# A change to a kernel

A Trainium2 kernel in Tile for eight cores. Each change is traced through the code before it is run; then its result is given, and at the end why.

## The inputs

From the reference program:

~~~python
kernel_name = 'mk_sandwich_d1_jaxref_r8_5be1b3'
~~~

The reference program's inputs, by name, type and shape, before any split over the cores:

~~~text
L0_attn_hidden_states: bfloat16 [2, 2048, 256]
L0_attn_ln_w: bfloat16 [256]
L0_attn_ln_b: bfloat16 [256]
L0_attn_W_in: bfloat16 [256, 1288]
L0_attn_dt_bias: bfloat16 [8]
L0_attn_A_log: bfloat16 [8]
L0_attn_D: bfloat16 [8]
L0_attn_norm_w: bfloat16 [512]
L0_attn_W_out: bfloat16 [512, 256]
L0_attn_fc1_w: bfloat16 [256, 1024]
L0_attn_fc1_b: bfloat16 [1024]
L0_attn_fc2_w: bfloat16 [1024, 256]
L0_attn_fc2_b: bfloat16 [256]
L0_ffn_gate_w: bfloat16 [8, 256]
L0_ffn_w1: bfloat16 [8, 176, 256]
L0_ffn_w2: bfloat16 [8, 176, 256]
L0_ffn_w3: bfloat16 [8, 256, 176]
L0_ffn_sw1: bfloat16 [352, 256]
L0_ffn_sw2: bfloat16 [352, 256]
L0_ffn_sw3: bfloat16 [256, 352]
~~~

## The kernel

This version passes the check below.

~~~python
import numpy as np
import ml_dtypes
import concourse.bass as bass
import concourse.tile as tile
from concourse import mybir
F32 = mybir.dt.float32
BF = mybir.dt.bfloat16
U32 = mybir.dt.uint32
ALU = mybir.AluOpType
ACT = mybir.ActivationFunctionType
AX = mybir.AxisListType
GROUPS = [list(range(8))]
EPS = 1e-5
A8 = ("core_a", "core_b", "hbm")
def input_shard_spec():
    return {
        "L0_attn_hidden_states": ("core_a", ("core_b", "hbm"), None),
        "L0_ffn_w1": (A8, None, None),
        "L0_ffn_w2": (A8, None, None),
        "L0_ffn_w3": (None, A8, None),
        "L0_ffn_sw1": (A8, None),
        "L0_ffn_sw2": (A8, None),
        "L0_ffn_sw3": (A8, None),
    }
def _consts():
    k = np.arange(128)
    ident = np.eye(128)
    ones = np.ones((128, 128))
    maskneg = np.where(k[:, None] > k[None, :], -30000.0, 0.0)
    sel_c = np.zeros((128, 8))
    sel_n = np.zeros((128, 8))
    for r in range(24):
        sel_c[r, r % 8] = 1.0
        sel_n[24 + r, r % 8] = 1.0
    sel_e = np.zeros((128, 4, 2, 64))
    for i in range(4):
        for gg in range(2):
            sel_e[:, i, gg, :] = sel_c[:, gg * 4 + i][:, None]
    cb = np.concatenate([ident, ones, sel_c, sel_n, sel_e.reshape(128, 512), maskneg], axis=1).astype(ml_dtypes.bfloat16)
    tri_u = (k[:, None] <= k[None, :]).astype(np.float32)
    tri_s = (k[:, None] > k[None, :]).astype(np.float32)
    cf = np.concatenate([tri_u, tri_s, np.ones((128, 128), np.float32)], axis=1).astype(np.float32)
    tab = np.zeros((8, 128, 6), np.float32)
    for me in range(8):
        for j in range(3):
            tab[me, :, j] = 1.0 if j < me % 4 else 0.0
            tab[me, :, 3 + j] = 0.0 if j < me % 4 else 1.0
    return cb, cf, tab
def kernel(tc, ins, outs):
    nc = tc.nc
    g = {k[3:].replace("attn_", "").replace("ffn_", ""): v for k, v in ins.items()}
    out = outs[0]
    cb_np, cf_np, tab_np = _consts()
    cb_d = nc.inline_tensor(cb_np, name="cb_d")
    cf_d = nc.inline_tensor(cf_np, name="cf_d")
    tab_d = nc.inline_tensor(tab_np, name="tab_d")
    ENG = mybir.EngineType
    def mm(o, l, r, start, stop):
        return nc.tensor.matmul(o, lhsT=l, rhs=r, start=start, stop=stop)
    def drain(*gens):
        gens = [(iter(x[0]), x[1]) if isinstance(x, tuple) else (iter(x), 1) for x in gens]
        while gens:
            for x in list(gens):
                for _ in range(x[1]):
                    if next(x[0], "end") == "end":
                        gens.remove(x)
                        break
    V, S, P = nc.vector, nc.scalar, nc.gpsimd
    with tc.sbuf_pool(name="w", bufs=1) as wp, tc.sbuf_pool(name="a", bufs=1) as ap, \
            tc.sbuf_pool(name="r", bufs=3) as rp, tc.psum_pool(name="ps", bufs=6) as pp, \
            tc.psum_pool(name="pacc", bufs=2) as pap, \
            tc.manual_schedule(engines={ENG.PE, ENG.Activation, ENG.DVE, ENG.Pool}):
        def ps(shape, dt=F32):
            return pp.tile(shape, dt, name="ps", tag="ps")
        def acc():
            return pap.tile([128, 2, 256], F32, name="acc", tag="acc")
        S.preload_act_table_set("natural_log_exp_and_others")
        x = ap.tile([128, 4, 256], BF, name="x")
        nc.sync.dma_start(out=x[:], in_=g["hidden_states"].rearrange("b (c p) d -> p (b c) d", p=128))
        cb = wp.tile([128, 912], BF, name="cb")
        nc.scalar.dma_start(out=cb[:], in_=cb_d[:, :])
        wv = g["W_in"].rearrange("(k p) n -> p k n", p=128)
        lnv = wp.tile([4, 128], BF, name="lnv")
        nc.sync.dma_start(out=lnv[0:2, :], in_=g["ln_w"].rearrange("(k p) -> k p", p=128))
        nc.sync.dma_start(out=lnv[2:4, :], in_=g["ln_b"].rearrange("(k p) -> k p", p=128))
        win = wp.tile([128, 2, 776], BF, name="win")
        nc.sync.dma_start(out=win[:], in_=wv[:, :, 512:1288])
        rowt = wp.tile([1, 280], BF, name="rowt")
        nc.sync.dma_start(out=rowt[0:1, 0:8], in_=g["dt_bias"][:].unsqueeze(0))
        nc.sync.dma_start(out=rowt[0:1, 8:16], in_=g["A_log"][:].unsqueeze(0))
        cf = wp.tile([128, 384], F32, name="cf")
        nc.sync.dma_start(out=cf[:], in_=cf_d[:, :])
        w3r = wp.tile([32, 8, 220], BF, name="w3r")
        nc.sync.dma_start(out=w3r[:, :, 0:176], in_=g["w3"].rearrange("e c i -> c e i"))
        nc.sync.dma_start(out=w3r[:, :, 176:220], in_=g["sw3"].rearrange("c (r j) -> c r j", r=8))
        wr = wp.tile([110, 2, 2, 256], BF, name="wr")
        for m, (wn, sn) in enumerate((("w1", "sw1"), ("w2", "sw2"))):
            nc.sync.dma_start(out=wr[:, m, 0, :], in_=g[wn][0, 0:110, :])
            nc.sync.dma_start(out=wr[0:66, m, 1, :], in_=g[wn][0, 110:176, :])
            nc.sync.dma_start(out=wr[66:110, m, 1, :], in_=g[sn][:, :])
        wzr = wp.tile([128, 2, 512], BF, name="wzr")
        nc.sync.dma_start(out=wzr[:], in_=wv[:, :, 0:512])
        nc.sync.dma_start(out=rowt[0:1, 16:24], in_=g["D"][:].unsqueeze(0))
        nc.sync.dma_start(out=rowt[0:1, 24:280], in_=g["fc2_b"][:].unsqueeze(0))
        vec = wp.tile([12, 128], BF, name="vec")
        nc.sync.dma_start(out=vec[0:8, :], in_=g["fc1_b"].rearrange("(k p) -> k p", p=128))
        nw = g["norm_w"].rearrange("(g i p) -> i g p", g=2, i=4)
        nc.sync.dma_start(out=vec[8:12, :].rearrange("i (g p) -> i g p", g=2), in_=nw)
        gwr = wp.tile([8, 256], BF, name="gwr")
        nc.sync.dma_start(out=gwr[:], in_=g["gate_w"][:, :])
        fc1 = wp.tile([128, 2, 1024], BF, name="fc1")
        nc.sync.dma_start(out=fc1[:], in_=g["fc1_w"].rearrange("(k p) n -> p k n", p=128))
        tab = wp.tile([128, 6], F32, name="tab")
        pid = nc.sync.partition_id()
        nc.sync.dma_start(out=tab[:], in_=tab_d[bass.ds(pid, 1), :, :].rearrange("o p f -> p (o f)"))
        fc2 = wp.tile([128, 8, 256], BF, name="fc2")
        nc.sync.dma_start(out=fc2[:], in_=g["fc2_w"].rearrange("(k p) n -> p k n", p=128))
        wo = wp.tile([128, 4, 256], BF, name="wo")
        for gg in range(2):
            nc.sync.dma_start(out=wo[64 * gg:64 * gg + 64, :, :],
                              in_=g["W_out"].rearrange("(g i p) n -> g p i n", g=2, i=4)[gg])
        ident = cb[:, 0:128]
        ones_bf = cb[:, 128:256]
        sel_c = cb[:, 256:264]
        sel_n = cb[:, 264:272]
        sel_e = cb[:, 272:784].rearrange("p (i q) -> p i q", i=4)
        maskneg = cb[:, 784:912]
        tri_u, tri_s, ones_f = cf[:, 0:128], cf[:, 128:256], cf[:, 256:384]
        wm = wp.tile([128, 512], BF, name="wm")
        V.memset(wm[:], 0.0)
        wps0 = ps([128, 512])
        for _ in range(9):
            mm(wps0[:], wm[:, 0:128], wm[:], True, True)
        epst = wp.tile([128, 2], F32, name="epst")
        P.memset(epst[:, 0:1], EPS)
        P.memset(epst[:, 1:2], EPS * EPS)
        mhalf = wp.tile([128, 2], F32, name="mhalf")
        P.memset(mhalf[:], -0.5)
        spl = ap.tile([128, 4, 128], BF, name="spl")
        P.memset(spl[:], 0.0)
        btz = ap.tile([128, 2, 512], BF, name="btz")
        V.memset(btz[:], 0.0)
        wsend = wp.tile([128, 16, 88], BF, name="wsend")
        P.memset(wsend[:, 12:16, :], 0.0)
        w3p = wp.tile([32, 14, 8, 16], BF, name="w3p")
        P.memset(w3p[:, 13], 0.0)
        iot = wp.tile([128, 8], F32, name="iot")
        P.iota(iot[:], pattern=[[1, 8]], base=0, channel_multiplier=0, allow_small_or_imprecise_dtypes=True)
        sbd = ap.tile([128, 4, 4, 128], BF, name="sbd")
        P.memset(sbd[:], 0.0)
        lcw = ap.tile([128, 3, 4], F32, name="lcw")
        P.memset(lcw[:], 1.0)
        def pw(dst):
            P.tensor_tensor(out=dst, in0=dst, in1=mhalf[:, 0:dst.shape[-1]], op=ALU.pow)
        vpid = V.partition_id()
        base = (vpid // 4) * 4
        st = ap.tile([128, 4, 6], F32, name="st0")
        mv = ap.tile([128, 4, 2], F32, name="mv0")
        rs = ap.tile([128, 4, 3], F32, name="rs0")
        xh = ap.tile([128, 4, 256], BF, name="xh")
        hsT = ap.tile([128, 2, 512], BF, name="hsT")
        vps = ps([128, 16], BF)
        nc.tensor.transpose(vps[:, 0:4], lnv[:], cb[0:4, 0:4])
        vecs = wp.tile([128, 16], F32, name="vecs")
        for a in range(2):
            cs = slice(2 * a, 2 * a + 2)
            for c in (2 * a, 2 * a + 1):
                V.bn_stats(out=st[:, c, :], in_=x[:, c, :])
            for c in (2 * a, 2 * a + 1):
                V.bn_aggr(out=mv[:, c, :], in_=st[:, c, :])
            S.activation(out=rs[:, cs, 1], in_=mv[:, cs, 1], func=ACT.Ln, scale=1.0 + EPS, bias=epst[:, 1:2])
            S.activation(out=rs[:, cs, 1], in_=rs[:, cs, 1], func=ACT.Exp, scale=-0.5)
        V.tensor_copy(out=vecs[:, 0:4], in_=vps[:, 0:4])
        tps = [ps([128, 512], BF) for _ in range(2)]
        for a in range(2):
            for c in (2 * a, 2 * a + 1):
                V.tensor_scalar(out=xh[:, c, :], in0=x[:, c, :], scalar1=mv[:, c, 0:1], scalar2=rs[:, c, 1:2],
                                op0=ALU.subtract, op1=ALU.mult)
        for a in range(2):
            for c in (2 * a, 2 * a + 1):
                for k in range(2):
                    nc.tensor.transpose(tps[a][:, k * 256 + (c % 2) * 128:k * 256 + (c % 2) * 128 + 128], xh[:, c, k * 128:(k + 1) * 128], ident)
            ta = slice(a * 256, a * 256 + 256)
            V.tensor_scalar(out=hsT[:, 0, ta], in0=tps[a][:, 0:256], scalar1=vecs[:, 0:1], scalar2=vecs[:, 2:3],
                            op0=ALU.mult, op1=ALU.add)
            V.tensor_scalar(out=hsT[:, 1, ta], in0=tps[a][:, 256:512], scalar1=vecs[:, 1:2], scalar2=vecs[:, 3:4],
                            op0=ALU.mult, op1=ALU.add)
        wc = wp.tile([128, 2, 4, 2, 64], BF, name="wc")
        wz = wp.tile([128, 2, 4, 2, 64], BF, name="wz")
        for k in range(2):
            P.tensor_copy(out=wc[:, k], in_=win[:, k, 256:768].rearrange("p (g i n) -> p i g n", g=2, i=4))
        P.tensor_copy(out=w3p[:, 0:13], in_=w3r[:, :, 0:208].rearrange("c e (b j) -> c b e j", j=16))
        P.tensor_copy(out=w3p[:, 13, :, 0:12], in_=w3r[:, :, 208:220])
        rps = ps([128, 40])
        mm(rps[:, 0:8], ones_bf[0:1, :], rowt[:, 8:16], True, True)
        negA = wp.tile([128, 8], F32, name="negA")
        S.activation(out=negA[:], in_=rps[:, 0:8], func=ACT.Exp)
        S.activation(out=rs[:, :, 0], in_=mv[:, :, 1], func=ACT.Ln, bias=epst[:, 0:1])
        S.activation(out=rs[:, :, 0], in_=rs[:, :, 0], func=ACT.Exp, scale=-0.5)
        s1 = ap.tile([128, 4, 256], F32, name="s1")
        def res0(c):
            P.tensor_scalar(out=s1[:, c, :], in0=x[:, c, :], scalar1=mv[:, c, 0:1], scalar2=rs[:, c, 0:1],
                            op0=ALU.subtract, op1=ALU.mult)
        res0(0)
        res0(1)
        dtps = ps([128, 4, 8])
        mm(dtps[:], ones_bf[0:1, :], rowt[:, 0:8].unsqueeze(1).to_broadcast([1, 4, 8]), True, False)
        for c in range(4):
            for k in range(2):
                mm(dtps[:, c, :], hsT[:, k, c * 128:(c + 1) * 128], win[:, k, 768:776], False, c == 3 and k == 1)
        dts = ap.tile([128, 8, 32], F32, name="dts")
        def d4(i):
            return dts[:, i, :].rearrange("p (c h) -> p c h", c=4)
        xt = ap.tile([128, 4, 256], BF, name="xt")
        dv, dn, du, dw, dl, dd, da, dln = range(8)
        def gen_dt():
            V.tensor_copy(out=d4(dv), in_=dtps[:])
            V.scalar_tensor_tensor(out=dts[:, dn, :], in0=dts[:, dv, :], scalar=-1.0, in1=dts[:, dv, :], op0=ALU.mult, op1=ALU.min)
            S.activation(out=dts[:, du, :], in_=dts[:, dn, :], func=ACT.Exp)
            yield
            S.activation(out=dts[:, dl, :], in_=dts[:, du, :], func=ACT.Ln, bias=1.0)
            V.tensor_scalar(out=dts[:, dw, :], in0=dts[:, du, :], scalar1=1.0, scalar2=-1.0, op0=ALU.add, op1=ALU.add)
            V.tensor_sub(out=dts[:, dw, :], in0=dts[:, du, :], in1=dts[:, dw, :])
            yield
            V.tensor_add(out=dts[:, dw, :], in0=dts[:, dw, :], in1=dts[:, dl, :])
            V.scalar_tensor_tensor(out=dts[:, dd, :], in0=dts[:, dv, :], scalar=0.0, in1=dts[:, dw, :], op0=ALU.max, op1=ALU.add)
            V.scalar_tensor_tensor(out=d4(da), in0=d4(dd), scalar=-1.0, in1=negA[:].unsqueeze(1).to_broadcast([128, 4, 8]), op0=ALU.mult, op1=ALU.mult)
            V.tensor_scalar(out=dts[:, dn, :], in0=dts[:, dd, :], scalar1=2.0 ** -60, scalar2=None, op0=ALU.max)
            V.tensor_scalar(out=dts[:, da, :], in0=dts[:, da, :], scalar1=-110.0, scalar2=None, op0=ALU.max)
            S.activation(out=dts[:, dln, :], in_=dts[:, dn, :], func=ACT.Ln)
            yield
            V.tensor_tensor(out=dts[:, dln, :], in0=dts[:, dln, :], in1=dts[:, dv, :], op=ALU.min)
        CT = ap.tile([128, 4, 512], BF, name="CT")
        def gen_proj():
            for c in range(4):
                tp = ps([128, 256])
                for k in range(2):
                    mm(tp[:], hsT[:, k, c * 128:(c + 1) * 128], win[:, k, 0:256], k == 0, k == 1)
                S.copy(out=xt[:, c, :], in_=tp[:])
                yield
        drain(gen_dt(), gen_proj())
        cps_ = {}
        def ctp(i):
            cps_[i] = ps([128, 512])
            for k in range(2):
                mm(cps_[i][:], wc[:, k, i].rearrange("p g n -> p (g n)"), hsT[:, k, :], k == 0, k == 1)
        def cte(i):
            S.copy(out=CT[:, i, :], in_=cps_[i][:])
        bp = ps([128, 512])
        for k in range(2):
            mm(bp[:], win[:, k, 128:256], hsT[:, k, :], k == 0, k == 1)
        for gg in range(2):
            S.copy(out=btz[64 * gg:64 * gg + 64, gg, :], in_=bp[64 * gg:64 * gg + 64, :])
        ctp(0)
        ctp(1)
        cps = ps([128, 3, 32])
        mm(cps[:, 0, :], tri_u, dts[:, da, :], True, True)
        mm(cps[:, 1, :], tri_s, dts[:, da, :], True, True)
        mm(cps[:, 2, :], ones_f, dts[:, da, :], True, True)
        ctp(2)
        ctp(3)
        wps = ps([128, 4, 220], BF)
        for m in range(2):
            for k in range(2):
                for hh in range(2):
                    nc.tensor.transpose(wps[:, m * 2 + k, hh * 110:hh * 110 + 110], wr[:, m, hh, k * 128:k * 128 + 128],
                                        cb[0:110, 0:110])
        cq = ap.tile([128, 2, 4, 8], F32, name="cq")
        cqf = cq[:].rearrange("p q c h -> p (q c h)")
        wst = ap.tile([128, 32], F32, name="wst")
        V.tensor_tensor(out=wst[:], in0=cps[:, 1, :], in1=dts[:, dln, :], op=ALU.add)
        S.activation(out=wst[:], in_=wst[:], func=ACT.Exp)
        V.tensor_copy(out=cq[:, 0, :, :], in_=cps[:, 0, :].rearrange("p (c h) -> p c h", c=4))
        V.tensor_tensor(out=cq[:, 1, :, :], in0=d4(dln), in1=cps[:, 0, :].rearrange("p (c h) -> p c h", c=4), op=ALU.subtract)
        totg = ap.tile([128, 4, 4], F32, name="totg")
        for gg in range(2):
            V.tensor_copy(out=totg[64 * gg:64 * gg + 64, :, :],
                          in_=cps[64 * gg:64 * gg + 64, 2, :].rearrange("p (c h) -> p c h", c=4)[:, :, gg * 4:gg * 4 + 4])
        edec = ap.tile([128, 4, 4], F32, name="edec")
        S.activation(out=edec[:], in_=totg[:], func=ACT.Exp)
        for i in range(4):
            cte(i)
        msg = ap.tile([128, 260], F32, name="msg")
        spv = spl[:, :, 0:48].rearrange("p c (q j h) -> p j q c h", q=2, j=3)
        rem = ap.tile([128, 2, 4, 8], F32, name="rem")
        V.tensor_copy(out=spv[:, 0], in_=cq[:])
        V.tensor_sub(out=rem[:], in0=cq[:], in1=spv[:, 0])
        V.tensor_sub(out=spv[:, 1], in0=cq[:], in1=spv[:, 0])
        V.tensor_sub(out=spv[:, 2], in0=rem[:], in1=spv[:, 1])
        stp = ps([128, 512], BF)
        for c in range(4):
            nc.tensor.transpose(stp[:, c * 128:(c + 1) * 128], spl[:, c, :], ident)
        T = ap.tile([128, 512], BF, name="T")
        V.tensor_copy(out=T[:], in_=stp[:])
        xw = ap.tile([128, 4, 8, 64], BF, name="xw")
        for c in range(4):
            (V if c == 1 else P).tensor_tensor(
                out=xw[:, c].rearrange("p (g i) q -> p g i q", g=2),
                in0=xt[:, c, 0:128].rearrange("p (g q) -> p g q", g=2).unsqueeze(2).to_broadcast([128, 2, 4, 64]),
                in1=wst[:, c * 8:c * 8 + 8].rearrange("p (g i) -> p g i", g=2).unsqueeze(3).to_broadcast([128, 2, 4, 64]),
                op=ALU.mult)
        epre = ap.tile([128, 4, 4], F32, name="epre")
        V.tensor_copy(out=epre[:, 0, :], in_=edec[:, 0, :])
        for c in range(1, 4):
            V.tensor_mul(out=epre[:, c, :] if c < 3 else msg[:, 256:260], in0=epre[:, c - 1, :], in1=edec[:, c, :])
        TS = ap.tile([128, 3, 4, 64], F32, name="TS")
        tmpS = ap.tile([128, 4, 64], F32, name="tmpS")
        def gen_st():
            for c in range(4):
                sp = ps([128, 4, 64])
                for gg in range(2):
                    mm(sp[64 * gg:64 * gg + 64], xt[:, c, 128 + gg * 64:192 + gg * 64], xw[:, c, gg * 4:gg * 4 + 4, :], True, True)
                dst = TS[:, c] if c < 3 else msg[:, 0:256].rearrange("p (i q) -> p i q", i=4)
                if c == 0:
                    V.tensor_copy(out=dst, in_=sp[:])
                else:
                    V.tensor_tensor(out=dst, in0=tmpS[:], in1=sp[:], op=ALU.add)
                if c < 3:
                    V.tensor_tensor(out=tmpS[:], in0=TS[:, c], in1=edec[:, c + 1, :].unsqueeze(2).to_broadcast([128, 4, 64]), op=ALU.mult)
                yield
        M = ap.tile([128, 4, 2, 512], BF, name="M")
        def gen_M(crange):
            for c in crange:
                tcs = slice(c * 128, c * 128 + 128)
                for gg in range(2):
                    dp = ps([128, 4, 128])
                    mm(dp[:], ident, maskneg.unsqueeze(1).to_broadcast([128, 4, 128]), True, False)
                    mm(dp[:], T[:, tcs], sel_n[:, gg * 4:gg * 4 + 4].unsqueeze(2).to_broadcast([128, 4, 128]), False, False)
                    for i in range(4):
                        mm(dp[:, i, :], sel_c[:, gg * 4 + i:gg * 4 + i + 1].to_broadcast([128, 128]), T[:, tcs], False, i == 3)
                    L = rp.tile([128, 4, 128], BF, name="L")
                    S.activation(out=L[:], in_=dp[:], func=ACT.Exp)
                    gp = ps([128, 4, 128])
                    mm(gp[:], btz[:, gg, tcs], CT[:, :, tcs], True, True)
                    V.tensor_tensor(out=M[:, c, gg, :].rearrange("p (i t) -> p i t", i=4), in0=gp[:], in1=L[:], op=ALU.mult)
                    yield
        CE = ap.tile([128, 4, 512], BF, name="CE")
        def gen_CE():
            for i in range(4):
                ep = ps([128, 512])
                mm(ep[:], sel_e[:, i, :], T[:], True, True)
                E_ = rp.tile([128, 512], BF, name="E_")
                S.activation(out=E_[:], in_=ep[:], func=ACT.Exp)
                V.tensor_tensor(out=CE[:, i, :], in0=CT[:, i, :], in1=E_[:], op=ALU.mult)
                yield
        W = wp.tile([128, 8, 1408], BF, name="W")
        gwT = wp.tile([128, 2, 8], BF, name="gwT")
        Dd = wp.tile([128, 8, 128], BF, name="Dd")
        rowb = wp.tile([128, 264], F32, name="rowb")
        def gen_W():
            wsu = wsend[:, :, 0:56].rearrange("p j (q b) -> p q j b", q=4)
            for q in range(4):
                S.copy(out=wsu[:, q, :, 0:13], in_=wps[:, q, 0:208].rearrange("p (b j) -> p j b", j=16))
                if q % 2:
                    yield
            S.copy(out=wsu[:, :, 0:12, 13], in_=wps[:, :, 208:220])
            w3ps = ps([128, 14, 32], BF)
            for b in range(14):
                nc.tensor.transpose(w3ps[:, b, :], w3p[:, b].rearrange("c e j -> c (e j)"), cb[0:32, 0:32])
            S.copy(out=wsend[:, 0:14, 56:88], in_=w3ps[:])
            yield
            gps = ps([128, 2, 8], BF)
            for k in range(2):
                nc.tensor.transpose(gps[:, k, :], gwr[:, k * 128:k * 128 + 128], cb[0:8, 0:8])
            S.copy(out=gwT[:], in_=gps[:])
            yield
        res0(2)
        res0(3)
        for k in range(2):
            P.tensor_copy(out=wz[:, k], in_=wzr[:, k].rearrange("p (g i n) -> p i g n", g=2, i=4))
        smsg = ap.tile([128, 8, 260], F32, name="smsg")
        prod = ap.tile([128, 3, 4, 64], F32, name="prod")
        Siv = ap.tile([128, 4, 64], F32, name="Si")
        def gen_si():
            eg = smsg[:, bass.ds(base, 3), 256:260]
            gf = ap.tile([128, 3, 4], F32, name="gf")
            u_, v_ = (tab[:, 3 * q:3 * q + 3].unsqueeze(2).to_broadcast([128, 3, 4]) for q in range(2))
            V.tensor_tensor(out=gf[:], in0=eg, in1=u_, op=ALU.mult)
            V.tensor_tensor(out=gf[:], in0=gf[:], in1=v_, op=ALU.add)
            V.tensor_tensor(out=lcw[:, 0], in0=gf[:, 1], in1=gf[:, 2], op=ALU.mult)
            V.tensor_copy(out=lcw[:, 1], in_=gf[:, 2])
            V.tensor_tensor(out=lcw[:], in0=lcw[:], in1=u_, op=ALU.mult)
            V.tensor_tensor(out=prod[:], in0=smsg[:, bass.ds(base, 3), 0:256].rearrange("p j (i q) -> p j i q", i=4),
                            in1=lcw[:].unsqueeze(3).to_broadcast([128, 3, 4, 64]), op=ALU.mult)
            V.tensor_add(out=prod[:, 0], in0=prod[:, 0], in1=prod[:, 1])
            V.tensor_add(out=Siv[:], in0=prod[:, 0], in1=prod[:, 2])
            yield
            for c in range(4):
                eng = V if c < 2 else P
                if c == 0:
                    for gg in range(2):
                        hs_ = slice(64 * gg, 64 * gg + 64)
                        V.tensor_copy(out=sbd[hs_, 0, :, gg * 64:gg * 64 + 64], in_=Siv[hs_])
                else:
                    t2 = rp.tile([128, 4, 64], F32, name="t2")
                    eng.tensor_tensor(out=t2[:], in0=Siv[:], in1=epre[:, c - 1, :].unsqueeze(2).to_broadcast([128, 4, 64]), op=ALU.mult)
                    for gg in range(2):
                        hs_ = slice(64 * gg, 64 * gg + 64)
                        eng.tensor_tensor(out=sbd[hs_, c, :, gg * 64:gg * 64 + 64], in0=t2[hs_], in1=TS[hs_, c - 1], op=ALU.add)
            yield
        gM, gC, gS, gW = gen_M((0, 1)), gen_CE(), gen_st(), gen_W()
        for u in range(4):
            next(gM)
            if u == 0:
                next(gS)
                next(gS)
            elif u < 3:
                next(gS)
            if u == 3:
                next(gC)
                next(gC)
            next(gW, None)
            if u == 1:
                rb = ps([128, 264])
                mm(rb[:], ones_bf[0:1, :], rowt[:, 16:280], True, True)
                V.tensor_copy(out=rowb[:], in_=rb[:])
                vps2 = ps([128, 12], BF)
                nc.tensor.transpose(vps2[:], vec[:], cb[0:12, 0:12])
                V.tensor_copy(out=vecs[:, 4:16], in_=vps2[:])
                for i in range(4):
                    V.tensor_scalar(out=wo[:, i, :], in0=wo[:, i, :], scalar1=vecs[:, 12 + i:13 + i], scalar2=None, op0=ALU.mult)
                P.tensor_tensor(out=Dd[:], in0=ident.unsqueeze(1).to_broadcast([128, 8, 128]),
                                in1=rowb[:, 0:8].unsqueeze(2).to_broadcast([128, 8, 128]), op=ALU.mult)
                P.tensor_tensor(out=s1[:], in0=s1[:], in1=rowb[:, 8:264].unsqueeze(1).to_broadcast([128, 4, 256]), op=ALU.add)
            if u == 2:
                with tc.collective(replica_groups=GROUPS, shared_outs=[smsg[:]], sems=1, stream="st") as cc:
                    (recv,) = cc.sems
                    cc.remote_dma_broadcast_einops(smsg[:], msg[:], remote_sem=recv, repeat="R p f -> S p R f")
                    cc.wait_inc(recv, 16, acquire=[smsg[:]])
        next(gC)
        next(gC)
        drain(gM, gC, gW)
        with tc.collective(replica_groups=GROUPS, shared_outs=[W[:]], sems=1, stream="w") as cc:
            (recv,) = cc.sems
            cc.remote_dma_broadcast_einops(W[:], wsend[:].rearrange("p j f -> p (j f)"), remote_sem=recv, repeat="R p f -> S p R f")
            cc.wait_inc(recv, 16, acquire=[W[:]])
        S.preload_act_table_set("gelu_apprx_tanh_and_others")
        gsi = gen_si()
        zs = ap.tile([128, 4, 512], BF, name="zs")
        def gen_z():
            for i in range(4):
                zp = ps([128, 512])
                for k in range(2):
                    mm(zp[:], wz[:, k, i].rearrange("p g n -> p (g n)"), hsT[:, k, :], k == 0, k == 1)
                th = rp.tile([128, 512], F32, name="th")
                S.activation(out=th[:], in_=zp[:], func=ACT.Tanh, scale=0.5)
                V.scalar_tensor_tensor(out=zs[:, i, :], in0=th[:], scalar=1.0, in1=zp[:], op0=ALU.add, op1=ALU.mult)
                yield
        hT = ap.tile([128, 8, 512], BF, name="hT")
        yg = ap.tile([128, 4, 512], BF, name="yg")
        sq = ap.tile([128, 4, 512], BF, name="sq")
        rq = ap.tile([128, 4], F32, name="rq")
        x1 = ap.tile([128, 4, 256], F32, name="x1")
        mr = ap.tile([128, 4], F32, name="mr")
        mr2 = ap.tile([128, 4], F32, name="mr2")
        xn1 = ap.tile([128, 4, 256], BF, name="xn1")
        xT = ap.tile([128, 2, 512], BF, name="xT")
        st_ = [ap.tile([128, 4, 6], F32, name=f"st{n}") for n in (1, 2, 3)]
        mv_ = [ap.tile([128, 4, 2], F32, name=f"mv{n}") for n in (1, 2, 3)]
        r_ = [ap.tile([128, 4], F32, name=f"r{n}") for n in (1, 2, 3)]
        cB = ap.tile([128, 512], BF, name="cB")
        def half(t):
            return slice(t * 256, t * 256 + 256), range(2 * t, 2 * t + 2), slice(2 * t, 2 * t + 2)
        def gen_fc1(t):
            ts, cr, cs = half(t)
            for j in range(8):
                hp = ps([128, 256])
                for k in range(2):
                    mm(hp[:], fc1[:, k, j * 128:j * 128 + 128], hsT[:, k, ts], k == 0, k == 1)
                S.activation(out=hT[:, j, ts], in_=hp[:], func=ACT.Gelu_apprx_tanh, bias=vecs[:, 4 + j:5 + j])
                yield
        def gen_fc2(t):
            ts, cr, cs = half(t)
            macc = acc()
            for j in range(8):
                for c in range(2):
                    mm(macc[:, c, :], hT[:, j, t * 256 + c * 128:t * 256 + c * 128 + 128], fc2[:, j, :], j == 0 and c == 0, j == 7 and c == 1)
                if j % 2:
                    yield
            V.tensor_tensor(out=s1[:, cs, :], in0=s1[:, cs, :], in1=macc[:], op=ALU.add)
        yps = {}
        def y_mm(t):
            ts, cr, cs = half(t)
            for c in cr:
                tcs = slice(c * 128, c * 128 + 128)
                yps[c] = ps([128, 4, 128])
                for i in range(4):
                    mm(yps[c][:, i, :], sbd[:, c, i, :], CE[:, i, tcs], i == 0, False)
            for c in cr:
                for lhs in range(2):
                    for gg in range(2):
                        r_m = Dd[:, gg * 4:gg * 4 + 4, :] if lhs == 0 else M[:, c, gg, :].rearrange("p (i t) -> p i t", i=4)
                        mm(yps[c][64 * gg:64 * gg + 64], xt[:, c, gg * 64:gg * 64 + 64], r_m, False, lhs == 1)
        def y_ev(t):
            for c in half(t)[1]:
                tcs = slice(c * 128, c * 128 + 128)
                V.scalar_tensor_tensor(out=yg[:, :, tcs], in0=yps[c][:], scalar=0.5, in1=zs[:, :, tcs], op0=ALU.mult, op1=ALU.mult)
                S.activation(out=sq[:, :, tcs], in_=yg[:, :, tcs], func=ACT.Square)
        def gen_yout(t, res):
            ts, cr, cs = half(t)
            aacc = acc()
            for n, c in enumerate(cr):
                tcs = slice(c * 128, c * 128 + 128)
                for i in range(4):
                    mm(aacc[:, n, :], yg[:, i, tcs], wo[:, i, :], n == 0 and i == 0, n == 1 and i == 3)
                yield
            qp = ps([128, 2])
            for n, c in enumerate(cr):
                tcs = slice(c * 128, c * 128 + 128)
                for i in range(4):
                    mm(qp[:, n:n + 1], sq[:, i, tcs], ones_bf[:, 0:1], n == 0 and i == 0, n == 1 and i == 3)
            V.tensor_scalar(out=rq[:, cs], in0=qp[:], scalar1=1.0 / 512, scalar2=EPS, op0=ALU.mult, op1=ALU.add)
            for c in cr:
                pw(rq[:, c:c + 1])
            res.append(aacc)
        def gen_ln(t, aacc):
            ts, cr, cs = half(t)
            def stats(q, c, src):
                V.bn_stats(out=st_[q][:, c, :], in_=src[:, c, :])
            def rst(q, c):
                V.bn_aggr(out=mv_[q][:, c, :], in_=st_[q][:, c, :])
                V.tensor_scalar(out=r_[q][:, c:c + 1], in0=mv_[q][:, c, 1:2], scalar1=EPS, scalar2=None, op0=ALU.add)
                pw(r_[q][:, c:c + 1])
            c0, c1 = cr
            for n, c in enumerate(cr):
                V.scalar_tensor_tensor(out=s1[:, c, :], in0=aacc[:, n, :], scalar=rq[:, c:c + 1], in1=s1[:, c, :], op0=ALU.mult, op1=ALU.add)
            yield
            stats(0, c0, s1)
            stats(0, c1, s1)
            rst(0, c0)
            rst(0, c1)
            yield
            for c in cr:
                V.scalar_tensor_tensor(out=x1[:, c, :], in0=s1[:, c, :], scalar=r_[0][:, c:c + 1], in1=x[:, c, :], op0=ALU.mult, op1=ALU.add)
            yield
            stats(1, c0, x1)
            stats(1, c1, x1)
            rst(1, c0)
            rst(1, c1)
            V.scalar_tensor_tensor(out=mr[:, cs], in0=mv_[0][:, cs, 0], scalar=-1.0, in1=r_[0][:, cs], op0=ALU.mult, op1=ALU.mult)
            yield
            V.scalar_tensor_tensor(out=mr2[:, c1:c1 + 1], in0=mv_[1][:, c1, 0:1], scalar=-1.0, in1=r_[1][:, c1:c1 + 1], op0=ALU.mult, op1=ALU.mult)
            V.tensor_scalar(out=xn1[:, c0, :], in0=x1[:, c0, :], scalar1=mv_[1][:, c0, 0:1], scalar2=r_[1][:, c0:c0 + 1], op0=ALU.subtract, op1=ALU.mult)
            S.activation(out=xn1[:, c1, :], in_=x1[:, c1, :], func=ACT.Identity, scale=r_[1][:, c1:c1 + 1], bias=mr2[:, c1:c1 + 1])
            yield
            tps = ps([128, 2, 256], BF)
            for n, c in enumerate(cr):
                for k in range(2):
                    nc.tensor.transpose(tps[:, k, n * 128:(n + 1) * 128], xn1[:, c, k * 128:(k + 1) * 128], ident)
            S.copy(out=xT[:, :, ts], in_=tps[:])
            yield
        def x1_fix(t):
            for c in half(t)[1]:
                S.activation(out=x1[:, c, :], in_=x1[:, c, :], func=ACT.Identity, bias=mr[:, c:c + 1])
        def gen_gate(t):
            ts, cr, cs = half(t)
            lps = ps([128, 2, 8])
            for n, c in enumerate(cr):
                for k in range(2):
                    mm(lps[:, n, :], xT[:, k, c * 128:c * 128 + 128], gwT[:, k, :], k == 0, k == 1)
            lgt = rp.tile([128, 2, 8], F32, name="lgt")
            V.tensor_copy(out=lgt[:], in_=lps[:])
            mx = rp.tile([128, 2, 8], F32, name="mx")
            ix = rp.tile([128, 2, 8], U32, name="ix")
            for c in range(2):
                V.max(out=mx[:, c, :], in_=lgt[:, c, :])
            pe = rp.tile([128, 2, 8], F32, name="pe")
            V.tensor_tensor(out=pe[:], in0=lgt[:], in1=mx[:, :, 0:1].to_broadcast([128, 2, 8]), op=ALU.subtract)
            S.activation(out=pe[:], in_=pe[:], func=ACT.Tanh, scale=0.5)
            yield
            for c in range(2):
                V.max_index(out=ix[:, c, :], in_max=mx[:, c, :], in_values=lgt[:, c, :])
            den = rp.tile([128, 2, 8], F32, name="den")
            ixf = rp.tile([128, 2, 2], F32, name="ixf")
            V.tensor_copy(out=ixf[:], in_=ix[:, :, 0:2])
            V.tensor_scalar(out=den[:], in0=pe[:], scalar1=-1.0, scalar2=1.0, op0=ALU.mult, op1=ALU.add)
            eq = rp.tile([128, 2, 2, 8], F32, name="eq")
            iob = iot[:].unsqueeze(1).to_broadcast([128, 2, 8])
            for q in range(2):
                V.tensor_tensor(out=eq[:, q], in0=iob, in1=ixf[:, :, q:q + 1].to_broadcast([128, 2, 8]), op=ALU.is_equal)
            V.reciprocal(out=den[:], in_=den[:])
            V.scalar_tensor_tensor(out=pe[:], in0=pe[:], scalar=1.0, in1=den[:], op0=ALU.add, op1=ALU.mult)
            V.tensor_tensor(out=eq[:, 0], in0=eq[:, 0], in1=eq[:, 1], op=ALU.add)
            sm = rp.tile([128, 2], F32, name="sm")
            V.tensor_reduce(out=sm[:], in_=pe[:], axis=AX.X, op=ALU.add)
            V.tensor_tensor(out=pe[:], in0=pe[:], in1=eq[:, 0], op=ALU.mult)
            comb = rp.tile([128, 2, 8, 16], BF, name="comb")
            V.reciprocal(out=sm[:], in_=sm[:])
            for c in range(2):
                V.tensor_scalar(out=comb[:, c], in0=pe[:, c].unsqueeze(2).to_broadcast([128, 8, 16]), scalar1=sm[:, c:c + 1], scalar2=None, op0=ALU.mult)
            yield
            cbp = ps([128, 256])
            for c in range(2):
                mm(cbp[:, c * 128:c * 128 + 128], comb[:, c].rearrange("p e j -> p (e j)"), ident, True, True)
            S.copy(out=cB[:, ts], in_=cbp[:])
            yield
        Wf = W[:].rearrange("p r (j f) -> p (r j) f", f=88)
        order = [11, 12, 13] + list(range(11))
        def gen_moe(t, res):
            ts, cr, cs = half(t)
            facc = None
            pend = []
            def down(bs, hh, first, last):
                for q, b in enumerate(bs):
                    for c in range(2):
                        mm(facc[:, c, :].rearrange("p (r j) -> p r j", r=8), hh[:, q, c * 128:c * 128 + 128],
                           W[:, :, b * 88 + 56:b * 88 + 88], first and q == 0 and c == 0, last and q == 1 and c == 1)
            slq = {}
            for n in range(9):
                if n < 7:
                    bs = order[2 * n:2 * n + 2]
                    h1 = ps([128, 2, 256])
                    h2 = ps([128, 2, 256])
                    for m, h in enumerate((h1, h2)):
                        for q, b in enumerate(bs):
                            for k in range(2):
                                mm(h[:, q, :], Wf[:, :, m * 28 + k * 14 + b], xT[:, k, ts], k == 0, k == 1)
                    sl = rp.tile([128, 2, 256], BF, name="sl")
                    S.activation(out=sl[:], in_=h1[:], func=ACT.Silu)
                    yield
                    if n == 1:
                        P.tensor_tensor(out=sl[:, 1], in0=sl[:, 1], in1=cB[:, ts], op=ALU.mult)
                    elif n > 1:
                        P.tensor_tensor(out=sl[:], in0=sl[:], in1=cB[:, ts].unsqueeze(1).to_broadcast([128, 2, 256]), op=ALU.mult)
                    slq[n] = (bs, sl, h2)
                if n >= 2:
                    if facc is None:
                        facc = acc()
                    down(slq[n - 2][0], slq[n - 2][1], n == 2, n == 8)
                if 1 <= n < 8:
                    bs_, sl_, h2_ = slq[n - 1]
                    hh = rp.tile([128, 2, 256], BF, name="hh")
                    V.tensor_tensor(out=hh[:], in0=h2_[:], in1=sl_[:], op=ALU.mult)
                    slq[n - 1] = (bs_, hh, None)
                if n == 8:
                    res.append(facc)
                yield
        resb = ap.tile([128, 4, 256], BF, name="resb")
        y2 = ap.tile([128, 4, 256], F32, name="y2")
        ov = out[:, :, :].flatten_outer_dims().rearrange("(r c p) d -> p r c d", r=8, c=4)
        def send(cs, nm):
            n_ = cs.stop - cs.start
            every = ap.tile([128, 8, n_, 256], BF, name=f"every{nm}")
            with tc.collective(replica_groups=GROUPS, shared_outs=[every[:]], sems=1, stream=f"o{nm}") as cc:
                (recv,) = cc.sems
                cc.remote_dma_broadcast_einops(every[:].rearrange("p r c d -> p r (c d)"), resb[:, cs, :].rearrange("p c d -> p (c d)"),
                                               remote_sem=recv, repeat="R p f -> S p R f")
                cc.wait_inc(recv, 16, acquire=[every[:]])
            for n in range(n_):
                nc.sync.dma_start(out=ov[:, :, cs.start + n], in_=every[:, :, n])
        def gen_out(t, facc):
            ts, cr, cs = half(t)
            for n, c in enumerate(cr):
                V.bn_stats(out=st_[2][:, c, :], in_=facc[:, n, :])
                V.bn_aggr(out=mv_[2][:, c, :], in_=st_[2][:, c, :])
                V.tensor_scalar(out=r_[2][:, c:c + 1], in0=mv_[2][:, c, 1:2], scalar1=EPS, scalar2=None, op0=ALU.add)
                pw(r_[2][:, c:c + 1])
            yield
            for n, c in enumerate(cr):
                V.tensor_scalar(out=y2[:, c, :], in0=facc[:, n, :], scalar1=mv_[2][:, c, 0:1], scalar2=r_[2][:, c:c + 1], op0=ALU.subtract, op1=ALU.mult)
                V.tensor_tensor(out=resb[:, c, :], in0=y2[:, c, :], in1=x1[:, c, :], op=ALU.add)
                if t == 1:
                    send(slice(c, c + 1), c)
                yield
            if t == 0:
                send(cs, "a")
            yield
        def seq(*fs):
            for f in fs:
                r = f()
                if r is not None:
                    yield from r
        ry, rf = [], []
        drain(gen_fc1(0))
        drain(gsi)
        drain(gen_z())
        S.preload_act_table_set("natural_log_exp_and_others")
        gM = gen_M((2, 3))
        next(gM)
        next(gM)
        y_mm(0)
        y_ev(0)
        drain(gen_fc2(0))
        drain(gen_yout(0, ry))
        lnA = gen_ln(0, ry[0])
        next(lnA)
        next(gM)
        next(lnA)
        next(gM)
        next(lnA)
        next(lnA)
        S.preload_act_table_set("gelu_apprx_tanh_and_others")
        drain(gen_fc1(1))
        S.preload_act_table_set("silu_and_others")
        drain(gen_fc2(1))
        y_mm(1)
        next(lnA)
        y_ev(1)
        yo = gen_yout(1, ry)
        gA, gB = gen_gate(0), gen_gate(1)
        next(lnA)
        next(yo)
        next(gA)
        next(yo)
        moe = gen_moe(0, rf)
        drain(yo)
        next(moe)
        next(moe)
        next(gA)
        lnB = gen_ln(1, ry[1])
        next(moe)
        next(gA)
        next(moe)
        next(lnB)
        next(lnB)
        next(moe)
        next(moe)
        next(lnB)
        next(lnB)
        next(moe)
        next(moe)
        next(lnB)
        next(moe)
        x1_fix(0)
        next(lnB)
        next(moe)
        next(moe)
        next(gB)
        next(moe)
        next(gB)
        next(moe)
        next(moe)
        moeB = gen_moe(1, rf)
        next(moeB)
        next(moe)
        next(moeB)
        next(moeB)
        next(gB)
        drain(moe)
        x1_fix(1)
        moe = moeB
        next(moe)
        next(moe)
        next(moe)
        drain(gen_out(0, rf[0]), moe)
        drain(gen_out(1, rf[1]))
~~~

## The check

Each version is built for the chip and then run in the instruction-level simulator with its race detector on. The run must end, and the outputs must be finite and agree with the reference within bounds. A version can fail by a data race, a semaphore race, a deadlock, NaN or inf, wrong values, a read of memory that it has not written, or a refusal by the build. The simulator fills memory that was never written with NaN and refuses most reads of bytes that still belong to an earlier tile. Tile gives a tile its slot at its first write; tiles of one tag take their slots in the order in which the code first writes them, while other ready work may be reordered; a deadlock over slots is found when the kernel is built. The race detector takes semaphore waits and drains, with what follows from them, as order. Queue order serves between TensorE's matmuls and transposes, except in the row-tile case below; on another engine it does not order a compute instruction's write after an earlier compute instruction's read, whatever the distance. It also counts as data races, when nothing orders them, two engines on one PSUM bank and 32-partition quadrant, reads included; two matmuls from different row tiles of one tiling mode into one bank and quadrant; and two Pool instructions in which different Q7 cores both read or both write the same 16 partitions, the cores being counted from each operand's start partition. A wait on an engine's compute instruction covers its earlier compute instructions. Most reads of SBUF or PSUM bytes last written under another tensor's name are refused, padding included.

## Change 1, to the kernel above

~~~diff
--- before.py
+++ after.py
@@ -596,43 +596,47 @@
             yield
         Wf = W[:].rearrange("p r (j f) -> p (r j) f", f=88)
         order = [11, 12, 13] + list(range(11))
-        def gen_moe(t, res):
-            ts, cr, cs = half(t)
+        def gen_moe(cr, res):
+            nt = 128 * len(cr)
+            ts = slice(cr[0] * 128, cr[0] * 128 + nt)
+            nb = 512 // nt
+            rounds = [order[i:i + nb] for i in range(0, 14, nb)]
+            R = len(rounds)
             facc = None
-            pend = []
+            slq = {}
             def down(bs, hh, first, last):
                 for q, b in enumerate(bs):
-                    for c in range(2):
+                    for c in range(len(cr)):
                         mm(facc[:, c, :].rearrange("p (r j) -> p r j", r=8), hh[:, q, c * 128:c * 128 + 128],
-                           W[:, :, b * 88 + 56:b * 88 + 88], first and q == 0 and c == 0, last and q == 1 and c == 1)
-            slq = {}
-            for n in range(9):
-                if n < 7:
-                    bs = order[2 * n:2 * n + 2]
-                    h1 = ps([128, 2, 256])
-                    h2 = ps([128, 2, 256])
+                           W[:, :, b * 88 + 56:b * 88 + 88], first and q == 0 and c == 0,
+                           last and q == len(bs) - 1 and c == len(cr) - 1)
+            for n in range(R + 2):
+                if n < R:
+                    bs = rounds[n]
+                    h1 = ps([128, len(bs), nt])
+                    h2 = ps([128, len(bs), nt])
                     for m, h in enumerate((h1, h2)):
                         for q, b in enumerate(bs):
                             for k in range(2):
                                 mm(h[:, q, :], Wf[:, :, m * 28 + k * 14 + b], xT[:, k, ts], k == 0, k == 1)
-                    sl = rp.tile([128, 2, 256], BF, name="sl")
-                    S.activation(out=sl[:], in_=h1[:], func=ACT.Silu)
+                    sl = rp.tile([128, nb, nt], BF, name="sl")
+                    S.activation(out=sl[:, 0:len(bs)], in_=h1[:], func=ACT.Silu)
                     yield
-                    if n == 1:
-                        P.tensor_tensor(out=sl[:, 1], in0=sl[:, 1], in1=cB[:, ts], op=ALU.mult)
-                    elif n > 1:
-                        P.tensor_tensor(out=sl[:], in0=sl[:], in1=cB[:, ts].unsqueeze(1).to_broadcast([128, 2, 256]), op=ALU.mult)
+                    q0 = sum(b >= 11 for b in bs)
+                    if q0 < len(bs):
+                        P.tensor_tensor(out=sl[:, q0:len(bs)], in0=sl[:, q0:len(bs)],
+                                        in1=cB[:, ts].unsqueeze(1).to_broadcast([128, len(bs) - q0, nt]), op=ALU.mult)
                     slq[n] = (bs, sl, h2)
                 if n >= 2:
                     if facc is None:
                         facc = acc()
-                    down(slq[n - 2][0], slq[n - 2][1], n == 2, n == 8)
-                if 1 <= n < 8:
+                    down(slq[n - 2][0], slq[n - 2][1], n == 2, n == R + 1)
+                if 1 <= n <= R:
                     bs_, sl_, h2_ = slq[n - 1]
-                    hh = rp.tile([128, 2, 256], BF, name="hh")
-                    V.tensor_tensor(out=hh[:], in0=h2_[:], in1=sl_[:], op=ALU.mult)
+                    hh = rp.tile([128, nb, nt], BF, name="hh")
+                    V.tensor_tensor(out=hh[:, 0:len(bs_)], in0=h2_[:], in1=sl_[:, 0:len(bs_)], op=ALU.mult)
                     slq[n - 1] = (bs_, hh, None)
-                if n == 8:
+                if n == R + 1:
                     res.append(facc)
                 yield
         resb = ap.tile([128, 4, 256], BF, name="resb")
@@ -648,8 +652,8 @@
                 cc.wait_inc(recv, 16, acquire=[every[:]])
             for n in range(n_):
                 nc.sync.dma_start(out=ov[:, :, cs.start + n], in_=every[:, :, n])
-        def gen_out(t, facc):
-            ts, cr, cs = half(t)
+        def gen_out(cr, facc):
+            cs = slice(cr[0], cr[0] + len(cr))
             for n, c in enumerate(cr):
                 V.bn_stats(out=st_[2][:, c, :], in_=facc[:, n, :])
                 V.bn_aggr(out=mv_[2][:, c, :], in_=st_[2][:, c, :])
@@ -659,11 +663,8 @@
             for n, c in enumerate(cr):
                 V.tensor_scalar(out=y2[:, c, :], in0=facc[:, n, :], scalar1=mv_[2][:, c, 0:1], scalar2=r_[2][:, c:c + 1], op0=ALU.subtract, op1=ALU.mult)
                 V.tensor_tensor(out=resb[:, c, :], in0=y2[:, c, :], in1=x1[:, c, :], op=ALU.add)
-                if t == 1:
-                    send(slice(c, c + 1), c)
                 yield
-            if t == 0:
-                send(cs, "a")
+            send(cs, cr[0])
             yield
         def seq(*fs):
             for f in fs:
@@ -702,7 +703,7 @@
         next(yo)
         next(gA)
         next(yo)
-        moe = gen_moe(0, rf)
+        moe = gen_moe((0, 1), rf)
         drain(yo)
         next(moe)
         next(moe)
@@ -730,7 +731,7 @@
         next(gB)
         next(moe)
         next(moe)
-        moeB = gen_moe(1, rf)
+        moeB = gen_moe((2,), rf)
         next(moeB)
         next(moe)
         next(moeB)
@@ -738,9 +739,28 @@
         next(gB)
         drain(moe)
         x1_fix(1)
-        moe = moeB
-        next(moe)
-        next(moe)
-        next(moe)
-        drain(gen_out(0, rf[0]), moe)
-        drain(gen_out(1, rf[1]))
+        o0 = gen_out((0, 1), rf[0])
+        next(moeB)
+        next(o0)
+        next(moeB)
+        next(o0)
+        next(moeB)
+        next(moeB)
+        next(o0)
+        next(o0)
+        next(moeB)
+        moeC = gen_moe((3,), rf)
+        next(moeC)
+        next(moeB)
+        next(moeC)
+        next(moeC)
+        drain(moeB)
+        o1 = gen_out((2,), rf[1])
+        next(moeC)
+        next(o1)
+        next(moeC)
+        next(moeC)
+        next(o1)
+        next(o1)
+        drain(moeC)
+        drain(gen_out((3,), rf[2]))
~~~

### Trace

1. Hunks in order.
- `gen_moe(cr, res)`: takes a tuple of chunks and sets `nt`, `ts`, `nb = 512 // nt`, `rounds` and `R`. Touches the psum tag `ps` (h1, h2), the `acc` bank, the `sl` and `hh` tags, `cB`, `xT`, `W`.
- The gating condition `n == 1` / `n > 1` becomes `q0 = sum(b >= 11 for b in bs)` and `if q0 < len(bs)`; the operand read is `cB[:, ts]`.
- `down` takes its bounds from `len(cr)` and `len(bs)`; the end becomes `n == R + 1`.
- `gen_out(cr, facc)`: `cs` comes from `cr`, with one `send(cs, cr[0])` at the end.
- Driver: `gen_moe((0, 1))`, `gen_moe((2,))`, `gen_moe((3,))`, with a new interleaving with `o0` and `o1`.

2. `gen_moe((0, 1))` by hand: nt = 256, ts = 0:256, nb = 2, rounds [11,12], [13,0], [1,2], ..., [9,10], R = 7.
- Round 0 has q0 = 2 = len(bs), so there is no gating. Round 1 has q0 = 1, so `sl[:, 1:2]` is gated with a [128,1,256] operand. Round 2 has q0 = 0, both blocks.
- These are the same blocks as before. The range is 9, with 7*2 + 2 = 16 yields. The last `down` is at n = 8 with q = 1, c = 1. This instance is equivalent.

3. `gen_moe((2,))` by hand: nt = 128, ts = 256:384, nb = 4, rounds [11,12,13,0], [1,2,3,4], [5,6,7,8], [9,10], R = 4, range 6, 10 yields.
- h1 is [128,4,128] fp32 = 512 columns = 2048 bytes, exactly one bank. In the last round it is [128,2,128], half a bank.
- `sl` is [128,4,128] BF, 1024 bytes per partition as before.
- Does the last round read unwritten halves of `sl` or `hh`? The activation writes `sl[:, 0:2]`, the product reads `sl_[:, 0:len(bs_)]` and writes `hh[:, 0:2]`, and `down` loops over two blocks. All reads are covered.

4. PSUM written bits. Within h, block q does k = 0 with start and then k = 1 at once, so a later block's start clears bits only of finished columns.
- For `facc` the start is at the first round, q = 0, c = 0 only, and the stop at the last round, q = 1, c = 0. Only `facc[:, 0, :]` is written, and `gen_out((2,))` reads `facc[:, n, :]` with n = 0 only.
- The Trainium skill's PSUM page says that `first_mm` clears the bank's bits and that later matmuls without it accumulate where the bit is set. The group is sound.

5. Gating in the new instance. Round 0 is now [11,12,13,0], so q0 = 3 < 4, and the Pool instruction runs in round 0:
`P.tensor_tensor(out=sl[:, q0:len(bs)], ..., in1=cB[:, ts].unsqueeze(1)...)` with ts = 256:384.
Formerly round 0 of the second half was [11,12], with no read of `cB`. Has `cB[:, 256:384]` been written when this read is issued?
- The sole writer is `S.copy(out=cB[:, ts], in_=cbp[:])` in `gen_gate(t)`. It lies after the second yield, so the third `next` executes it. `gA` writes 0:256; `gB` writes 256:512.

6. Driver order, counted.
- `next(gB)` #1 stops after Tanh. After `next(moe)`, `next(gB)` #2 stops after `comb`. Two `next(moe)` follow.
- `next(moeB)` #1: h1, h2, Silu, then stops at the inner yield.
- `next(moe)`, which is moe call 15.
- `next(moeB)` #2 resumes right after that yield: q0 = 3 < 4, so the Pool multiply of block 0 by `cB[:, 256:384]` is emitted here.
- `next(moeB)` #3: round 1 matmuls and Silu, then stops.
- `next(gB)` #3: only now are `cbp` and the copy into `cB[:, 256:512]` emitted.
The read therefore precedes the write in the code by two generator calls.

7. Can dependency tracking reverse the two? A read traced before a write gives a write-after-read edge: the copy waits for the Pool read, not the other way round. Pool and Activation are both named in `manual_schedule`, and the traced dependency direction holds on any timing.
- `cB` is a single tile with its own tag in pool `a`, bufs = 1. Its slot was taken by `gA`'s write of columns 0:256; nothing in the code writes columns 256:384 earlier. `cB` has no memset.
- So block 0 of chunk 2 is multiplied by never-written bytes on every schedule and every core. Unless the read is stopped, NaN passes through `sl`, `hh` and the `down` matmuls into `facc` and `resb`.

8. Does anything fail earlier, at build? Slots of tag `ps`, six of them, taken in order: moe h1_6, h2_6, B0 h1, h2, B1 h1, h2, then `cbp`.
- `cbp` can have a slot, since h1_6's Silu is issued. B2 can have two, with h2_6 consumed at moe call 15 and B0 h1's Silu issued. B3 can have two, with B0 h2 consumed at moeB #4 and B1 h1's Silu issued.
- C0 can have two, with B1 h2 consumed at moeB #6 and `cbp` copied. C1 can have two, with B2 h1 and h2 consumed by #8. No slot waits for a later-issued reader.

9. `acc`, two slots. `facc` of chunks 0 and 1 and that of chunk 2 are live together. Chunk 3's first write is at moeC call 6.
- `o0` issues its last `facc` read in its third `next`, before moeC starts, so the slot frees. Chunk 2's `facc` is first written at moeB call 6, after `lnB` read `aacc`. No cycle.

10. `gen_out` and `send`. `o0` yields four times: statistics, chunk 0, chunk 1, send. The four `next(o0)` reach the send. `o1` yields statistics, chunk 2, send; three calls reach it.
- The names are every0, every2 and every3 with sizes 2, 1, 1 chunks, the same total as before. `rf[1]` exists after `drain(moeB)` and `rf[2]` after `drain(moeC)`.
- `x1_fix(1)` precedes both `o1` and the last output. moeC starts after `gB` #3, so its `cB` read is covered. These places are sound.

11. Weighing: the slot counts and shapes let the build through, and the certain fault is Pool's round-0 read of `cB[:, 256:384]` ahead of its only write. It is ordered, so it is not a race. The forecast is failure at that read of unwritten memory; the nearest alternative is that it is reported as the NaN with which the simulator fills such bytes.

Verdict before the run: it reads memory that it has not written, or goes out of bounds (chance of passing: 3 in 100).

### Result

The version read memory that it had not written, or went out of bounds.

~~~text
concourse.bass_interp.WorkerFailure: Worker process crashed during simulation: 1 (exit code 1), 2 (exit code 1), 3 (exit code 1), 5 (exit code 1), 6 (exit code 1), 8 (exit code 1)
Worker 1 raised RuntimeError: Attempt to read data for sbuf tensor cB_522 (id: 91) accessed memory that's uninitialized
(The other workers' errors are in this exception's `raised`, and on stderr.)
~~~

## Trying a fix

Steps 5 to 7 found it: the uninitialized read of cB_522 is the round-0 gate of `gen_moe((2,), rf)` on `cB[:, 256:384]`, emitted by its second `next`. The third `next(gB)`, whose copy writes 256:512, must come before it.

~~~diff
--- before.py
+++ after.py
@@ -735,7 +735,7 @@
         next(moeB)
         next(moe)
-        next(moeB)
-        next(moeB)
         next(gB)
+        next(moeB)
+        next(moeB)
         drain(moe)
         x1_fix(1)
~~~

The copy into `cB[:, 256:512]` now precedes both later gates in the code, so each waits for it. `cbp` is first written before round 1's `h1` and `h2`; the six `ps` slots still come free, since the product of `h2_6` is emitted at moe call 15. `comb` is emitted earlier, so no queue cycle arises. The remaining risk is a fault in the last rounds, the three sends or the unwritten half of `facc`, all traced as sound. Chance of passing: 88 in 100.

The patched version passed the check.

The run confirms that the earlier third `next(gB)` leaves no race, deadlock, NaN or wrong value; the patched version was not run on a chip. The patch cures the fault. It gives up only that chunk 2's round-0 gate and its round-1 matmuls and Silu are issued ahead of `cbp`. "both later gates" miscounts: the copy now precedes four gates of chunk 2 and four of chunk 3. `moeC` already started after the copy, so no other place needs mending.

## Why change 1 failed

The rule is Tile's, which takes dependencies in the order of the code: a read traced before the write of its bytes is not held back for that write; Tile orders the write after it.

In the original kernel the second half's round 0 was [11, 12], ungated. Block 0 was gated on the fourth `next(moeB)`, after the copy.

By the code a chip would be harmed: block 0 of chunk 2 would be weighted by whatever bytes lay in `cB`. That was not run.

The trace in hindsight. The forecast was right, and steps 5 and 6 decided it. Recounting agrees: 16 yields for (0, 1), 10 for (2,), and moe call 15 directly before the second `next(moeB)`.

The result settles step 11's doubt between a stopped read and a NaN: the read was refused. Step 8's claim that the build goes through is borne out, since the simulation ran. Step 7's "every core" follows from the code; the message lists six workers and prints only worker 1's error. The patched version passed, which bears out steps 9 and 10 on `acc`, the outputs and the sends.

To carry over. When a change regroups the work inside an interleaved generator, recompute which round first reads each shared tile, and check by counting `next` calls that the generator writing those columns has emitted the write before then.
